# A change to a kernel

A Trainium2 kernel in Tile for eight cores. Each change is traced through the code before it is run; then its result is given, and at the end why.

## The inputs

From the reference program:

~~~python
kernel_name = 'mk_seq_preln_d2_jaxref_r8_6f1332'
~~~

The reference program's inputs, by name, type and shape, before any split over the cores:

~~~text
L0_attn_x: bfloat16 [16, 256, 128]
L0_attn_w_qkv: bfloat16 [384, 128]
L0_attn_w_o: bfloat16 [128, 128]
L0_ffn_wf: bfloat16 [128, 128]
L0_ffn_uf: bfloat16 [128, 128]
L0_ffn_bf: bfloat16 [128]
L0_ffn_wi: bfloat16 [128, 128]
L0_ffn_ui: bfloat16 [128, 128]
L0_ffn_bi: bfloat16 [128]
L0_ffn_wc: bfloat16 [128, 128]
L0_ffn_uc: bfloat16 [128, 128]
L0_ffn_bc: bfloat16 [128]
L0_ffn_wo: bfloat16 [128, 128]
L0_ffn_uo: bfloat16 [128, 128]
L0_ffn_bo: bfloat16 [128]
L0_ffn_in_c: bfloat16 [128]
L1_attn_Wq: bfloat16 [128, 128]
L1_attn_Wk: bfloat16 [128, 128]
L1_attn_Wv: bfloat16 [128, 128]
L1_attn_Wo: bfloat16 [128, 128]
L1_ffn_gate_w: bfloat16 [64, 128]
L1_ffn_gate_bias: bfloat16 [64]
L1_ffn_We_gate: bfloat16 [64, 128, 64]
L1_ffn_We_up: bfloat16 [64, 128, 64]
L1_ffn_We_down: bfloat16 [64, 64, 128]
L1_ffn_Ws_gate: bfloat16 [128, 64]
L1_ffn_Ws_up: bfloat16 [128, 64]
L1_ffn_Ws_down: bfloat16 [64, 128]
~~~

## The kernel

This version passes the check below. Parts that the changes do not touch are left out, as marked.

~~~python
import numpy as np
import concourse.bass as bass
from concourse import mybir
from concourse.masks import make_identity
F32, BF, FP = mybir.dt.float32, mybir.dt.bfloat16, mybir.dt.float16
AF, ALU, AX = mybir.ActivationFunctionType, mybir.AluOpType, mybir.AxisListType
GROUPS = [list(range(8))]
EPS = 1e-5
def input_shard_spec():
    return {}
def _positions():
    eps = float(np.finfo(np.float32).eps)
    idx = np.arange(256, dtype=np.float32)
    scale = (1.0 / (10000.0 ** (np.arange(0, 8, 2, dtype=np.float32) / 8) + eps)).astype(np.float32)
# ... lines 15 to 20 stand in the diff
    mm = nc.tensor.matmul
    with (
        tc.sbuf_pool(name="const", bufs=1) as cp,
        tc.sbuf_pool(name="work", bufs=1) as wp,
        tc.sbuf_pool(name="loop", bufs=3) as lp,
        tc.psum_pool(name="psum", bufs=1) as pp,
    ):
        def bank(k, shape, dt, name):
            return pp.tile(shape, dt, name=name, offset=2048 * k)
        def after(dma, inst, why):
            tc.add_manual_dep(
                dma.ins, inst.ins.name,
                mybir.DependencyInfo(mybir.DependencyClass.Sync, mybir.DependencyReason.DATA), reason=why,
            )
        with tc.manual_schedule(engines={mybir.EngineType.PE, mybir.EngineType.Activation, mybir.EngineType.DVE}):
            x = ins["L0_attn_x"]
            raw = cp.tile([128, 10, 128], BF, name="raw")
            W = {n: i for i, n in enumerate(("wv", "wo0", "wi", "wf", "wc", "ui", "uf", "uc", "wo", "uo"))}
            nc.scalar.dma_start(out=raw[:, 0, :], in_=ins["L0_attn_w_qkv"][256:384, :])
            nc.scalar.dma_start(out=raw[:, 1, :], in_=ins["L0_attn_w_o"][:, :])
            pid = nc.sync.partition_id()
            xo = cp.tile([128, 4, 128], BF, name="xo")
            xs = cp.tile([128, 4, 128], BF, name="xs")
            nc.sync.dma_start(
                out=xo[:].rearrange("p (b i) d -> p b (i d)", b=2),
                in_=x[bass.ds(pid * 2, 2), :, :].rearrange("b (p i) d -> p b (i d)", i=2),
            )
            for j in range(4):
                nc.sync.dma_start(out=xs[:, j, :], in_=x[4 * j : 4 * j + 4, bass.ds(pid * 32, 32), :])
            rows = cp.tile([1, 4, 128], BF, name="rows")
            for i, k in enumerate(("bi", "bf", "bc")):
                nc.sync.dma_start(out=rows[:, i, :], in_=ins["L0_ffn_" + k][:].unsqueeze(0))
            inc = cp.tile([128, 1], BF, name="inc")
            nc.sync.dma_start(out=inc[:], in_=ins["L0_ffn_in_c"][:].unsqueeze(1))
            for k in ("wo", "uo"):
                nc.sync.dma_start(out=raw[:, W[k], :], in_=ins["L0_ffn_" + k][:, :])
            gwr = cp.tile([64, 128], BF, name="gwr")
            nc.sync.dma_start(out=gwr[:], in_=ins["L1_ffn_gate_w"][:, :])
            nc.sync.dma_start(out=rows[:, 3, :], in_=ins["L0_ffn_bo"][:].unsqueeze(0))
            sqkvo = cp.tile([128, 4, 128], BF, name="sqkvo")
            for i, k in enumerate(("Wq", "Wk", "Wv", "Wo")):
                nc.sync.dma_start(out=sqkvo[:, i, :], in_=ins["L1_attn_" + k][:, :])
            gbias = cp.tile([128, 64], BF, name="gbias")
            nc.sync.dma_start(out=gbias[:], in_=ins["L1_ffn_gate_bias"][:].unsqueeze(0).broadcast_to([128, 64]))
            wsg = cp.tile([128, 2, 64], BF, name="wsg")
            nc.sync.dma_start(out=wsg[:, 0, :], in_=ins["L1_ffn_Ws_gate"][:, :])
            nc.sync.dma_start(out=wsg[:, 1, :], in_=ins["L1_ffn_Ws_up"][:, :])
            wsd = cp.tile([64, 128], BF, name="wsd")
            nc.sync.dma_start(out=wsd[:], in_=ins["L1_ffn_Ws_down"][:, :])
            epst = cp.tile([128, 1], F32, name="epst")
            nc.vector.memset(epst[:], EPS)
            warm = cp.tile([128, 2], F32, name="warm")
# ... lines 73 to 93 left out
            def rstd(rs, mv, sl, name):
                n = sl.stop - sl.start
                ve = wp.tile([128, n], F32, name="ve_" + name)
                nc.gpsimd.tensor_scalar(out=ve[:], in0=mv[:, sl, 1], scalar1=EPS, scalar2=1.0, op0=ALU.add, op1=ALU.mult)
                nc.gpsimd.tensor_tensor(rs[:, sl], ve[:], mhalf[:, 0:n], op=ALU.pow)
# ... lines 99 to 102 left out
            def center(dst, src, mv, rs, i):
                nc.vector.tensor_scalar(
                    out=dst, in0=src, scalar1=mv[:, i, 0:1], scalar2=rs[:, i : i + 1], op0=ALU.subtract, op1=ALU.mult
                )
            gp = bank(5, [128, 2], F32, "gp")
# ... lines 108 to 141 left out
            with tc.collective(replica_groups=GROUPS, shared_outs=[vall[:]], sems=1) as cc:
                (rs_,) = cc.sems
                cc.remote_dma_broadcast_einops(vall[:], umine[:], remote_sem=rs_, repeat="R p f -> S p R f")
# ... lines 145 to 219 left out
            wg = cp.tile([128, 64, 64], BF, name="wg")
            wu = cp.tile([128, 64, 64], BF, name="wu")
            wd = cp.tile([128, 16, 2, 128], BF, name="wd")
# ... lines 223 to 238 left out
            tri = cp.tile([128, 128], BF, name="tri")
# ... lines 240 to 294 left out
            PF = {
# ... lines 296 to 299 left out
            AFl = {
# ... lines 301 to 303 left out
            DF = {
# ... lines 305 to 308 left out
            def run(table, t):
                for f, *a in table.get(t, ()):
                    f(*a)
                    if f is f_ag:
                        rstd(rs2, mv2, slice(a[0], a[0] + 1), f"2{a[0]}")
            run(DF, -1)
            for t in range(16):
                gv = gview(t // 4)[:, t % 4, :, :]
                for s, n in enumerate(("ui", "uf", "uc")):
                    mm(gv[:, s, :], wT[n + "v"][:], pv[:, 0, :], start=False, stop=(t == 0), skip_group_check=True)
                    if t:
                        mm(gv[:, s, :], wT[n + "w"][:], pv[:, 1, :], start=False, stop=True, skip_group_check=True)
                run(PF, t)
                nc.scalar.activation(st[:, 0:3, :], gv[:, 0:3, :], AF.Tanh)
                run(AFl, t)
                pv = lp.tile([128, 2, 32], FP, name="pv", tag="pv")
                nc.vector.scalar_tensor_tensor(
                    out=pv[:], in0=st[:, 0:2, :], scalar=1.0, in1=st[:, 2:4, :], op0=ALU.add, op1=ALU.mult
                )
                if t < 15:
                    st = lp.tile([128, 4, 32], F32, name="st", tag="st")
                    nc.vector.scalar_tensor_tensor(
                        out=st[:, 3, :], in0=pv[:, 1, :], scalar=0.5, in1=pv[:, 0, :], op0=ALU.mult, op1=ALU.add
                    )
                run(DF, t)
            cT = wp.tile([128, 2, 8, 32], FP, name="cT")
            with tc.collective(replica_groups=GROUPS, shared_outs=[cT[:]], sems=1) as cc:
                (rs_,) = cc.sems
                cc.remote_dma_broadcast_einops(cT[:], pv[:], remote_sem=rs_, repeat="R p v f -> S p v R f")
# ... lines 338 to 340 left out
            x2 = wp.tile([128, 4, 128], F32, name="x2")
            h = wp.tile([128, 4, 128], F32, name="h")
            mv3 = wp.tile([128, 4, 2], F32, name="mv3")
            rs3 = wp.tile([128, 4], F32, name="rs3")
            xn3 = wp.tile([128, 4, 128], FP, name="xn3")
            xT3 = wp.tile([128, 2, 256], FP, name="xT3")
            qT = wp.tile([128, 2, 256], FP, name="qT")
            kM = wp.tile([128, 2, 4, 256], FP, name="kM")
            tp3, PQ, V = {}, {}, {}
            st3 = wp.tile([128, 4, 6], F32, name="st3")
            def A_hp(i):
                for v, n in enumerate(("uov", "uow")):
                    mm(hv(i), cTf[:, v, i % 2 : 256 : 2], wT[n][:], start=False, stop=(v == 1), skip_group_check=True)
            def A_h(i):
                return nc.scalar.activation(h[:, i, :], hv(i), AF.Tanh)
            def A_x2(i):
                nc.vector.tensor_add(x2[:, i, :], x1[:, i, :], h[:, i, :])
            def A_bn(i):
# ... lines 359 to 366 stand in the diff
                else:
                    PQ[b] = bank(6, [128, 512], F32, "pq1")
# ... lines 369 to 378 stand in the diff
                if eng == "a":
                    nc.scalar.copy(dst, tp3[b][:])
                else:
                    nc.vector.tensor_copy(dst, tp3[b][:])
            def A_qk(b):
                for w in (1, 0):
                    mm(PQ[b][:, 256 * w : 256 * w + 256], sqkvo[:, w, :], xT3[:, b, :], start=False, stop=True, skip_group_check=True)
            def A_vv(b):
# ... lines 387 to 394 stand in the diff
                else:
                    nc.vector.tensor_scalar(
                        out=kM[:, b, j, :], in0=PQ[b][:, 256:512], scalar1=kmask[:, j : j + 1], scalar2=None, op0=ALU.mult
                    )
            def A_v(b, eng):
                src = V[b][:].rearrange("p q (h d) -> p q h d", h=16)
                if eng == "a":
# ... lines 402 to 430 stand in the diff
                    O[b] = bank(7 - b, [128, 2, 16, 9], F32, f"O{b}")
                o = O[b]
                for a in range(2):
                    hh = 4 * (2 * gpair + a) + j
                    mm(o[:, 0, hh, :], P[u][:, a, 0:128], va[:, b, 0, hh, :], start=True, stop=True, skip_group_check=True)
                    mm(o[:, 1, hh, :], P[u][:, a, 128:256], va[:, b, 0, hh, :], start=True, stop=False, skip_group_check=True)
                    mm(o[:, 1, hh, :], P[u][:, a, 256:384], va[:, b, 1, hh, :], start=False, stop=True, skip_group_check=True)
            x3 = wp.tile([128, 4, 128], F32, name="x3")
            mv4 = wp.tile([128, 4, 2], F32, name="mv4")
            rs4 = wp.tile([128, 4], F32, name="rs4")
            xn4 = wp.tile([128, 4, 128], F32, name="xn4")
            xT4 = wp.tile([128, 4, 128], BF, name="xT4")
            xT4f = wp.tile([128, 4, 128], F32, name="xT4f")
            cwd = [nc.dram_tensor(f"cwd{b}", [64, 256], BF) for b in range(2)]
            cwb = [cp.tile([128, 16, 256], BF, name=f"cwb{b}") for b in range(2)]
            Q = [{}, {}]
            def tile1(b, name, shape, dt=F32):
                Q[b][name] = wp.tile(shape, dt, name=f"{name}{b}")
# ... lines 449 to 457 stand in the diff
                    rec[:].rearrange("p q h -> p (q h)").unsqueeze(2).broadcast_to([128, 32, 8]),
                )
            def p_tpo(b):
                Q[b]["tpo"] = bank(7 - b, [128, 2, 128], FP, f"tpo{b}")
                for q in range(2):
                    nc.tensor.transpose(Q[b]["tpo"][:, q, :], Q[b]["on"][:, q, :], idh[:])
            def p_onT(b, eng):
                dst = tile1(b, "onT", [128, 256], FP)[:]
                src = Q[b]["tpo"][:].rearrange("p q t -> p (q t)")
                if eng == "a":
                    nc.scalar.copy(dst, src)
                else:
                    nc.vector.tensor_copy(dst, src)
            def p_ao(b):
                Q[b]["ao"] = bank(7 - b, [128, 2, 128], F32, f"ao{b}")
                for q in range(2):
                    mm(Q[b]["ao"][:, q, :], Q[b]["onT"][:, q:256:2], sqkvo[:, 3, :], start=True, stop=True)
            def p_x3(b):
                nc.vector.tensor_add(x3[:, two(b), :], Q[b]["ao"][:], x2[:, two(b), :])
            def p_ln(b):
                st4 = tile1(b, "st4", [128, 2, 6])
                for q in range(2):
# ... lines 480 to 486 stand in the diff
            def p_tq(b):
                Q[b]["tq"] = bank(7 - b, [128, 2, 128], F32, f"tq{b}")
                for q in range(2):
                    nc.tensor.transpose(Q[b]["tq"][:, q, :], xn4[:, 2 * b + q, :], idf[:])
            def p_xTf(b):
                nc.vector.tensor_copy(xT4f[:, two(b), :], Q[b]["tq"][:])
            def p_xT(b, eng):
                if eng == "a":
                    nc.scalar.copy(xT4[:, two(b), :], Q[b]["tq"][:])
                else:
                    nc.vector.tensor_copy(xT4[:, two(b), :], Q[b]["tq"][:])
            def r_lg(b):
                Q[b]["lg"] = bank(7 - b, [128, 2, 64], F32, f"lg{b}")
                for q in range(2):
                    mm(Q[b]["lg"][:, q, :], xT4f[:, 2 * b + q, :], gwT[:], start=True, stop=True)
            def r_th(b):
                nc.scalar.activation(tile1(b, "th", [128, 2, 64])[:], Q[b]["lg"][:], AF.Tanh, scale=0.5)
            def r_sc(b):
                sc = tile1(b, "sc", [128, 2, 64])
                nc.vector.tensor_scalar(out=sc[:], in0=Q[b]["th"][:], scalar1=0.5, scalar2=0.5, op0=ALU.mult, op1=ALU.add)
                nc.vector.tensor_add(tile1(b, "sb", [128, 2, 64])[:], sc[:], gbias[:].unsqueeze(1).broadcast_to([128, 2, 64]))
            def r_max(b, q):
                if q == 0:
                    tile1(b, "m8", [128, 16, 8])
                for gq in range(8):
                    nc.vector.max(out=Q[b]["m8"][:, 8 * q + gq, :], in_=Q[b]["sb"][:, q, 8 * gq : 8 * gq + 8])
            def r_grp(b):
                m8 = Q[b]["m8"]
                gs = tile1(b, "gs", [128, 2, 8])
                nc.vector.tensor_add(gs[:].rearrange("p q g -> p (q g)"), m8[:, :, 0], m8[:, :, 1])
                g8 = tile1(b, "g8", [128, 2, 8])
                pen = tile1(b, "pen", [128, 2, 8])
# ... lines 519 to 524 left out
            def r_mk(b):
                nc.vector.tensor_tensor(
                    tile1(b, "mk", [128, 2, 64])[:].rearrange("p q (g e) -> p (q g) e", g=8),
                    Q[b]["sb"][:].rearrange("p q (g e) -> p (q g) e", g=8),
                    Q[b]["pen"][:].rearrange("p q g -> p (q g)").unsqueeze(2).broadcast_to([128, 16, 8]),
                    op=ALU.add,
                )
            def r_top(b):
                t8 = tile1(b, "t8", [128, 2, 8])
                mr = tile1(b, "mr", [128, 2, 64])
                mk = Q[b]["mk"]
                for q in range(2):
                    nc.vector.max(out=t8[:, q, :], in_=mk[:, q, :])
                for q in range(2):
                    nc.vector.match_replace(out=mr[:, q, :], in_to_replace=t8[:, q, :], in_values=mk[:, q, :], imm_value=1e30)
            def r_sel(b):
                wsel = tile1(b, "wsel", [128, 2, 64])
                ssum = tile1(b, "ssum", [128, 2])
                for q in range(2):
                    nc.vector.scalar_tensor_tensor(
                        out=wsel[:, q, :], in0=Q[b]["mr"][:, q, :], scalar=1e29, in1=Q[b]["sc"][:, q, :], op0=ALU.is_ge,
                        op1=ALU.mult, accum_out=ssum[:, q : q + 1],
                    )
            def r_sum(b):
                rsum = tile1(b, "rsum", [128, 2])
                nc.vector.tensor_scalar(out=rsum[:], in0=Q[b]["ssum"][:], scalar1=1e-20, scalar2=None, op0=ALU.add)
                nc.vector.reciprocal(rsum[:], rsum[:])
            def r_cw(b):
                cw = tile1(b, "cw", [128, 2, 64], BF)
                for q in range(2):
                    nc.vector.tensor_scalar(
                        out=cw[:, q, :], in0=Q[b]["wsel"][:, q, :], scalar1=Q[b]["rsum"][:, q : q + 1], scalar2=2.5,
                        op0=ALU.mult, op1=ALU.mult,
                    )
            def r_tcw(b):
                Q[b]["tcw"] = bank(7 - b, [64, 2, 128], BF, f"tcw{b}")
                for q in range(2):
                    nc.tensor.transpose(Q[b]["tcw"][:, q, :], Q[b]["cw"][:, q, :], idb[:])
            def r_out(b):
                cwT = tile1(b, "cwT", [64, 256], BF)
                nc.vector.tensor_copy(cwT[:], Q[b]["tcw"][:].rearrange("p q t -> p (q t)"))
                nc.sync.dma_start(out=cwd[b][:, :], in_=cwT[:])
                src = cwd[b][:, :].rearrange("(q e) t -> e q t", e=4)
                for c in range(2):
                    for e in range(4):
                        nc.sync.dma_start(
# ... lines 571 to 685 stand in the diff
                with tc.collective(replica_groups=GROUPS, shared_outs=[oall[b][:]], sems=1) as cc:
                    (rs_,) = cc.sems
                    cc.remote_dma_broadcast_einops(oall[b][:], om[:].rearrange("p q d -> p (q d)"), remote_sem=rs_, repeat="R p f -> S p R f")
                    cc.wait_inc(rs_, 16, acquire=[oall[b][:]])
# ... lines 690 to 745 stand in the diff
~~~

## The check

Each version is built for the chip and then run in the instruction-level simulator with its race detector on. The run must end, and the outputs must be finite and agree with the reference within bounds. A version can fail by a data race, a semaphore race, a deadlock, NaN or inf, wrong values, a read of memory that it has not written, or a refusal by the build. The simulator fills memory that was never written with NaN and refuses most reads of bytes that still belong to an earlier tile. Tile gives a tile its slot at its first write; tiles of one tag take their slots in the order in which the code first writes them, while other ready work may be reordered; a deadlock over slots is found when the kernel is built.

## Change 1, to the kernel above

~~~diff
--- before.py
+++ after.py
@@ -15,6 +15,73 @@
     ang = (idx[:, None] * scale[None, :]).astype(np.float32)
     pos = np.stack([np.sin(ang), np.cos(ang)], axis=-1).reshape(256, 8)
     return np.ascontiguousarray(np.tile(pos.T, (16, 1))).astype(np.float32)
+class Plan:
+    AFTER = {"PE": 190, "ACT": 110, "DVE": 100, "POOL": 100, "DMA": 60}
+    def __init__(self):
+        self.eng, self.dep, self.fn, self.bias = [], [], [], []
+        self.users, self.last = {}, {}
+    def op(self, eng, fn, deps=(), ps=(), bias=0):
+        k = len(self.eng)
+        dep = set(deps)
+        for t in ps:
+            dep |= t["war"]
+            t["users"].add(k)
+        self.eng.append(eng)
+        self.dep.append(dep)
+        self.fn.append(fn)
+        self.bias.append(bias)
+        return k
+    def tile(self, *banks):
+        war = set()
+        for b in banks:
+            war |= self.last[b]["users"] if b in self.last else set()
+        t = {"war": war, "users": set()}
+        for b in banks:
+            self.last[b] = t
+        return t
+    def run(self, emit=True):
+        n = len(self.eng)
+        best = [min(e.values()) for e in self.eng]
+        out = [[] for _ in range(n)]
+        for k in range(n):
+            for d in self.dep[k]:
+                out[d].append(k)
+        rank = [0] * n
+        for k in reversed(range(n)):
+            rank[k] = best[k] + max((rank[j] + 100 for j in out[k]), default=0) + self.bias[k]
+        missing = [len(d) for d in self.dep]
+        ready = [0] * n
+        free = {}
+        pend = {k for k in range(n) if missing[k] == 0}
+        start, end, chosen = {}, {}, {}
+        now = 0
+        while pend:
+            took = False
+            for k in sorted(pend, key=lambda k: (-rank[k], k)):
+                if ready[k] > now:
+                    continue
+                for e in sorted(self.eng[k], key=lambda e: self.eng[k][e]):
+                    if free.get(e, 0) <= now:
+                        start[k], end[k], chosen[k] = now, now + self.eng[k][e], e
+                        free[e] = end[k]
+                        pend.discard(k)
+                        for j in out[k]:
+                            missing[j] -= 1
+                            ready[j] = max(ready[j], end[k] + self.AFTER[e])
+                            if missing[j] == 0:
+                                pend.add(j)
+                        took = True
+                        break
+                if took:
+                    break
+            if not took:
+                times = [t for t in free.values() if t > now] + [ready[k] for k in pend if ready[k] > now]
+                now = min(times)
+        order = sorted(range(n), key=lambda k: (start[k], k))
+        if emit:
+            for k in order:
+                self.fn[k](chosen[k])
+        return order, start, end, chosen
 def kernel(tc, ins, outs):
     nc = tc.nc
     out = outs[0]
@@ -359,8 +426,6 @@
                 nc.vector.bn_stats(out=st3[:, i, :], in_=x2[:, i, :])
             def A_ag(i):
                 nc.vector.bn_aggr(out=mv3[:, i, :], in_=st3[:, i, :])
-                if i % 2:
-                    rstd(rs3, mv3, slice(i - 1, i + 1), f"3{i}")
             def A_pos(b):
                 if b == 0:
                     PQ[b] = bank(0, [128, 512], F32, "pq0")
@@ -369,10 +434,10 @@
                 for w in (1, 0):
                     mm(PQ[b][:, 256 * w : 256 * w + 256], idh[:], posT[:], start=(w == 1), stop=False, skip_group_check=True)
             def A_xn(i):
+                center(xn3[:, i, :], x2[:, i, :], mv3, rs3, i)
+            def A_tp(i):
                 if i % 2 == 0:
                     tp3[i // 2] = bank(6 + i // 2, [128, 2, 128], FP, f"tp3{i}")
-                center(xn3[:, i, :], x2[:, i, :], mv3, rs3, i)
-            def A_tp(i):
                 nc.tensor.transpose(tp3[i // 2][:, i % 2, :], xn3[:, i, :], idh[:])
             def A_xT(b, eng):
                 dst = xT3[:, b, :].rearrange("c (p i) -> c i p", i=2)
@@ -387,8 +452,11 @@
                 V[b] = bank(1 if b == 0 else 6, [128, 2, 128], F32, f"v{b}")
                 for q in range(2):
                     mm(V[b][:, q, :], xT3[:, b, 128 * q : 128 * q + 128], sqkvo[:, 2, :], start=True, stop=True, skip_group_check=True)
-            def A_q(b):
-                nc.vector.tensor_copy(qT[:, b, :], PQ[b][:, 0:256])
+            def A_q(b, eng):
+                if eng == "a":
+                    nc.scalar.copy(qT[:, b, :], PQ[b][:, 0:256])
+                else:
+                    nc.vector.tensor_copy(qT[:, b, :], PQ[b][:, 0:256])
             def A_k(b, j, eng):
                 if eng == "a":
                     nc.scalar.activation(kM[:, b, j, :], PQ[b][:, 256:512], AF.Copy, scale=kmask[:, j : j + 1])
@@ -402,29 +470,29 @@
                     nc.scalar.copy(va[:, b, :, :, 0:8], src)
                 else:
                     nc.vector.tensor_copy(va[:, b, :, :, 0:8], src)
+            sslot = [1, 2, 1, 2] + [(u + 2) % 3 for u in range(4, 16)]
             units = [(b, j, gpair) for b in range(2) for j in range(4) for gpair in range(2)]
             S, P, O = {}, {}, {}
             def B_s(u):
                 b, j, gpair = units[u]
-                S[u] = bank(2 * ((u + 1) % 3), [128, 2, 512], F32, f"S{u}")
+                S[u] = bank(2 * sslot[u], [128, 2, 512], F32, f"S{u}")
                 for c in range(2):
                     for a in range(2):
                         r = slice(32 * (2 * gpair + a), 32 * (2 * gpair + a) + 32)
                         cols, q0 = (slice(0, 256), 0) if c == 0 else (slice(256, 384), 128)
                         mm(S[u][:, a, cols], kM[r, b, j, 128 * c : 128 * c + 128], qT[r, b, q0:], start=True, stop=True)
             def B_e(u):
-                P[u] = lp.tile([128, 2, 384], BF, name="P", tag="P", bufs=6)
+                P[u] = lp.tile([128, 2, 384], BF, name="P", tag="P", bufs=12)
                 nc.scalar.activation(P[u][:], S[u][:, :, 0:384], AF.Exp, scale=float(128.0**-0.5))
-            def B_m(u):
-                for a in range(2):
-                    dg = P[u][:, a, :].rearrange("p (c q) -> p c q", c=3)[:, 0:3:2, :]
-                    if a:
-                        nc.gpsimd.affine_select(
-                            out=dg, in_=dg, pattern=[[0, 2], [1, 128]], compare_op=ALU.is_ge, fill=0.0, base=0,
-                            channel_multiplier=-1,
-                        )
-                    else:
-                        nc.vector.tensor_tensor(dg, dg, tri[:].unsqueeze(1).broadcast_to([128, 2, 128]), op=ALU.min)
+            def B_m(u, a, eng):
+                dg = P[u][:, a, :].rearrange("p (c q) -> p c q", c=3)[:, 0:3:2, :]
+                if eng == "POOL":
+                    nc.gpsimd.affine_select(
+                        out=dg, in_=dg, pattern=[[0, 2], [1, 128]], compare_op=ALU.is_ge, fill=0.0, base=0,
+                        channel_multiplier=-1,
+                    )
+                else:
+                    nc.vector.tensor_tensor(dg, dg, tri[:].unsqueeze(1).broadcast_to([128, 2, 128]), op=ALU.min)
             def B_o(u):
                 b, j, gpair = units[u]
                 if b not in O:
@@ -449,9 +517,10 @@
                 return Q[b][name]
             def two(b):
                 return slice(2 * b, 2 * b + 2)
+            def p_rec(b):
+                nc.vector.reciprocal(tile1(b, "rec", [128, 2, 16])[:], O[b][:, :, :, 8])
             def p_on(b):
-                rec = tile1(b, "rec", [128, 2, 16])
-                nc.vector.reciprocal(rec[:], O[b][:, :, :, 8])
+                rec = Q[b]["rec"]
                 nc.vector.tensor_mul(
                     tile1(b, "on", [128, 2, 128], FP)[:].rearrange("p q (h d) -> p (q h) d", d=8),
                     O[b][:].rearrange("p q h d -> p (q h) d")[:, :, 0:8],
@@ -480,7 +549,6 @@
                     nc.vector.bn_stats(out=st4[:, q, :], in_=x3[:, 2 * b + q, :])
                 for q in range(2):
                     nc.vector.bn_aggr(out=mv4[:, 2 * b + q, :], in_=st4[:, q, :])
-                rstd(rs4, mv4, two(b), f"4{b}")
             def p_xn(b):
                 for q in range(2):
                     center(xn4[:, 2 * b + q, :], x3[:, 2 * b + q, :], mv4, rs4, 2 * b + q)
@@ -571,115 +639,53 @@
                             out=cwb[b][32 * e : 32 * e + 32, 8 * c : 8 * c + 8, :],
                             in_=src[e, 8 * c : 8 * c + 8, :].unsqueeze(0).broadcast_to([32, 8, 256]),
                         )
-            A_pos(0)
-            for i in range(4):
-                A_hp(i)
-            h0 = A_h(0)
-            after(
-                nc.sync.dma_start(
-                    out=wd[:].rearrange("p q s h -> p q (s h)"),
-                    in_=ins["L1_ffn_We_down"][:, :, :].rearrange("(q e) (f s) h -> (e f) q (s h)", e=4, s=2),
-                ),
-                h0, "after the second exchange",
-            )
-            for i in range(1, 4):
-                A_h(i)
-            A_x2(0)
-            A_x2(1)
-            A_bn(0)
-            A_bn(1)
-            A_ag(0)
-            A_ag(1)
-            A_x2(2)
-            A_x2(3)
-            A_bn(2)
-            A_bn(3)
-            A_ag(2)
-            A_ag(3)
-            for i in range(2):
-                A_xn(i)
-                A_tp(i)
-            A_xT(0, "a")
-            A_qk(0)
-            A_k(0, 0, "a")
-            A_q(0)
-            B_s(0)
-            B_s(1)
-            A_vv(0)
-            A_k(0, 1, "v")
-            A_v(0, "v")
-            A_k(0, 2, "v")
-            A_k(0, 3, "v")
-            PF = {
-                0: [(A_tp, 2), (A_tp, 3), (A_pos, 1)], 2: [(A_qk, 1)], 7: [(A_vv, 1)],
-                10: [(p_tpo, 0)], 11: [(p_ao, 0)], 14: [(p_tq, 0)], 15: [(r_lg, 0)],
-            }
-            DF = {
-                -1: [(A_xn, 2), (A_xn, 3)], 1: [(A_xT, 1, "v")], 2: [(A_q, 1)], 3: [(A_k, 1, 0, "v")], 4: [(A_k, 1, 1, "v")],
-                5: [(A_k, 1, 2, "v")], 6: [(A_k, 1, 3, "v")], 7: [(A_v, 1, "v")],
-                9: [(p_on, 0)], 10: [(p_onT, 0, "v")], 11: [(p_x3, 0), (p_ln, 0)], 13: [(p_xn, 0)],
-                14: [(p_xTf, 0), (p_xT, 0, "v")],
-            }
-            run(DF, -1)
-            for u in range(16):
-                B_e(u)
-                if u + 2 < 16:
-                    B_s(u + 2)
-                run(PF, u)
-                run(DF, u)
-                B_m(u)
-                if u:
-                    B_o(u - 1)
             oall = [cp.tile([128, 8, 256], BF, name=f"oall{b}") for b in range(2)]
             T, T2, y = {}, {}, {}
             def xf(b):
                 return xT4[:, 2 * b : 2 * b + 2, :].rearrange("p a t -> p (a t)")
-            turn = [4]
-            def gu(n):
-                t = [bank((turn[0] + k) % 6, [128, n], F32, f"gu{turn[0] + k}") for k in range(2)]
-                turn[0] += 2
-                return t
-            def shared(b):
-                Gp, Up = gu(256)
-                mm(Gp[0:64, :], wsg[:, 0, :], xf(b), start=True, stop=True)
-                mm(Up[0:64, :], wsg[:, 1, :], xf(b), start=True, stop=True)
-                Ss = tile1(b, "Ss", [64, 256], BF)
-                nc.scalar.activation(Ss[:], Gp[0:64, :], AF.Silu)
-                Q[b]["Us"] = Up
-            def shared_t(b):
-                nc.vector.tensor_mul(tile1(b, "Ts", [64, 256], BF)[:], Q[b]["Us"][0:64, :], Q[b]["Ss"][:])
-            def shared_y(b):
-                y[b] = bank(7 - b, [128, 2, 128], F32, f"y{b}")
-                for q in range(2):
-                    mm(y[b][:, q, :], Q[b]["Ts"][:, q * 128 : q * 128 + 128], wsd[:], start=(q == 0), stop=False, skip_group_check=True)
-            SG, UU = {}, {}
-            def C_up(n):
+            SG, UU, GP, UP = {}, {}, {}, {}
+            gbank = {}
+            def X_gate(n, b, width):
+                GP[n] = bank(gbank[n][0], [128, width], F32, f"gp{n}")
+                C_mm(n, GP[n], wg, wsg[:, 0, :], b)
+            def X_up(n, b, width):
+                UP[n] = bank(gbank[n][1], [128, width], F32, f"up{n}")
+                C_mm(n, UP[n], wu, wsg[:, 1, :], b)
+            def C_mm(n, dst, w, ws, b):
+                if n >= 32:
+                    mm(dst[0:64, :], ws, xf(b), start=True, stop=True)
+                    return
+                wq = w[:, 4 * (n % 16) : 4 * (n % 16) + 4, :].rearrange("p e f -> p (e f)")
+                for k in range(2):
+                    mm(dst[:, 256 * k : 256 * k + 256], wq[:, k:256:2], xf(b), start=True, stop=True)
+            def C_silu(n):
+                SG[n] = lp.tile([128, 512], BF, name="Sg", tag="Sg", bufs=12)
+                nc.scalar.activation(SG[n][:], GP[n][:], AF.Silu)
+            def C_ev(n):
+                UU[n] = lp.tile([128, 512], BF, name="U", tag="U", bufs=12)
+                nc.scalar.copy(UU[n][:], UP[n][:])
+            def C_t(n, eng):
+                T[n] = lp.tile([128, 2, 256], BF, name="T", tag="T", bufs=24)
+                e = nc.gpsimd if eng == "POOL" else nc.vector
+                e.tensor_mul(T[n][:].rearrange("p k t -> p (k t)"), (UU[n] if n in UU else UP[n])[:], SG[n][:])
+            def C_w(n, eng):
                 b, i = divmod(n, 16)
-                Gp, Up = gu(512)
-                for w, dst in ((wg, Gp), (wu, Up)):
-                    wq = w[:, 4 * i : 4 * i + 4, :].rearrange("p e f -> p (e f)")
-                    for k in range(2):
-                        mm(dst[:, 256 * k : 256 * k + 256], wq[:, k:256:2], xf(b), start=True, stop=True)
-                SG[n] = lp.tile([128, 512], BF, name="Sg", tag="Sg", bufs=6)
-                nc.scalar.activation(SG[n][:], Gp[:], AF.Silu)
-                UU[n] = Up
-                if n in onact:
-                    UU[n] = lp.tile([128, 512], BF, name="U", tag="U", bufs=6)
-                    nc.scalar.copy(UU[n][:], Up[:])
-            def C_t(n):
-                T[n] = lp.tile([128, 2, 256], BF, name="T", tag="T", bufs=17)
-                eng = nc.gpsimd if n in onpool else nc.vector
-                eng.tensor_mul(T[n][:].rearrange("p k t -> p (k t)"), UU[n][:], SG[n][:])
-            def C_w(n):
-                b, i = divmod(n, 16)
-                T2[n] = lp.tile([128, 2, 256], BF, name="T2", tag="T2", bufs=10)
-                eng = nc.gpsimd if n % 2 == 0 and n < 31 else nc.vector
-                eng.tensor_mul(T2[n][:], T[n][:], cwb[b][:, i, :].unsqueeze(1).broadcast_to([128, 2, 256]))
+                T2[n] = lp.tile([128, 2, 256], BF, name="T2", tag="T2", bufs=20)
+                e = nc.gpsimd if eng == "POOL" else nc.vector
+                e.tensor_mul(T2[n][:], T[n][:], cwb[b][:, i, :].unsqueeze(1).broadcast_to([128, 2, 256]))
             def C_down(n):
                 b, i = divmod(n, 16)
                 for k in range(2):
                     for q in range(2):
                         mm(y[b][:, q, :], T2[n][:, k, q * 128 : q * 128 + 128], wd[:, i, k, :], start=False, stop=(i == 15 and k == 1), skip_group_check=True)
+            def shared_silu(b):
+                nc.scalar.activation(tile1(b, "Ss", [64, 256], BF)[:], GP[32 + b][0:64, :], AF.Silu)
+            def shared_t(b):
+                nc.vector.tensor_mul(tile1(b, "Ts", [64, 256], BF)[:], UP[32 + b][0:64, :], Q[b]["Ss"][:])
+            def shared_y(b):
+                y[b] = bank(7 - b, [128, 2, 128], F32, f"y{b}")
+                for q in range(2):
+                    mm(y[b][:, q, :], Q[b]["Ts"][:, q * 128 : q * 128 + 128], wsd[:], start=(q == 0), stop=False, skip_group_check=True)
             def store(b):
                 om = wp.tile([128, 2, 128], BF, name=f"om{b}")
                 nc.vector.tensor_add(om[:], y[b][:], x3[:, 2 * b : 2 * b + 2, :])
@@ -690,56 +696,129 @@
                 nc.sync.dma_start(
                     out=out[:, :, :].rearrange("(r b) (p i) d -> b p r (i d)", b=2, i=2)[b], in_=oall[b][:]
                 )
-            onact = {n for n in range(32) if n % 8 in (0, 2, 4, 6, 7)}
-            onpool = {0, 2, 4, 6, 8}
-            PF = {
-                3: [(r_tcw, 0)], 4: [(shared_y, 0)], 5: [(p_tq, 1)], 6: [(r_lg, 1)],
-                12: [(r_tcw, 1)], 14: [(shared, 1)], 16: [(shared_y, 1)],
-            }
-            AFl = {5: [(p_xT, 1, "a")], 6: [(r_th, 1)]}
-            DF = {
-                -1: [(r_sc, 0), (r_max, 0, 0), (r_max, 0, 1), (p_on, 1)],
-                0: [(r_grp, 0), (shared_t, 0), (r_mk, 0)], 1: [(r_top, 0)], 2: [(r_sel, 0), (r_sum, 0), (r_cw, 0), (p_x3, 1)],
-                3: [(r_out, 0), (p_ln, 1)], 4: [(p_xn, 1)], 5: [(p_xTf, 1)], 7: [(r_sc, 1), (r_max, 1, 0)],
-                8: [(r_max, 1, 1), (r_grp, 1)], 9: [(r_mk, 1), (r_top, 1)], 10: [(r_sel, 1), (r_sum, 1)],
-                11: [(r_cw, 1)], 12: [(r_out, 1)], 15: [(shared_t, 1)],
-            }
-            shared(0)
-            r_th(0)
-            B_o(15)
-            run(DF, -1)
-            nw = nd = 0
-            for n in range(32):
-                C_up(n)
-                if n == 2:
-                    p_tpo(1)
-                    p_onT(1, "a")
-                    p_ao(1)
-                run(PF, n)
-                run(AFl, n)
-                if n == 2:
-                    run(DF, 0)
-                    C_t(0)
-                    run(DF, 1)
-                    C_t(1)
-                if n >= 2:
-                    run(DF, n)
-                    C_t(n)
-                wt = max(0, min(n - 1, -(-(n - 9) * 32 // 22)))
-                while nw < wt:
-                    C_w(nw)
-                    nw += 1
-                while nd < wt - 5:
-                    C_down(nd)
-                    nd += 1
-                    if nd == 16:
-                        store(0)
-            while nd < 32:
-                if nw < 32:
-                    C_w(nw)
-                    nw += 1
-                C_down(nd)
-                nd += 1
-                if nd == 16:
-                    store(0)
-            store(1)
+            pl = Plan()
+            op, tile = pl.op, pl.tile
+            def first_h():
+                i = A_h(0)
+                after(
+                    nc.sync.dma_start(
+                        out=wd[:].rearrange("p q s h -> p q (s h)"),
+                        in_=ins["L1_ffn_We_down"][:, :, :].rearrange("(q e) (f s) h -> (e f) q (s h)", e=4, s=2),
+                    ),
+                    i, "after the second exchange",
+                )
+            hpt = [tile(4), tile(5)]
+            hpo = [[op({"PE": 214}, lambda e, i=i: A_hp(i), ps=[hpt[i // 2]]) for i in (2 * b, 2 * b + 1)] for b in range(2)]
+            x2o, rso = [], []
+            for i in range(4):
+                ho = op({"ACT": 158}, (lambda e: first_h()) if i == 0 else (lambda e, i=i: A_h(i)), hpo[i // 2], [hpt[i // 2]])
+                xo_ = op({"DVE": 202}, lambda e, i=i: A_x2(i), [ho])
+                x2o.append(xo_)
+            for b in range(2):
+                bn = [op({"DVE": 202}, lambda e, i=i: A_bn(i), [x2o[i]]) for i in (2 * b, 2 * b + 1)]
+                ag = [op({"DVE": 75}, lambda e, i=2 * b + q: A_ag(i), [bn[q]]) for q in range(2)]
+                rso.append(op({"POOL": 975}, lambda e, b=b: rstd(rs3, mv3, two(b), f"3{b}"), ag))
+            kmo, qo, vo, So, Eo, Mo, Oo = {}, {}, {}, {}, {}, {}, {}
+            pqt, O_t = [tile(0), None], [None, None]
+            def qkv(b):
+                tpt = tile(6 + b)
+                if b == 1:
+                    pqt[1] = tile(6)
+                po = op({"PE": 430}, lambda e: A_pos(b), ps=[pqt[b]])
+                xn = [op({"DVE": 256}, lambda e, i=i: A_xn(i), [rso[b]]) for i in (2 * b, 2 * b + 1)]
+                tp = [op({"PE": 107}, lambda e, i=2 * b + q: A_tp(i), [xn[q]] + ([] if q == 0 else [xn[0]]), [tpt]) for q in range(2)]
+                xt = op({"ACT": 264} if b == 0 else {"DVE": 331}, lambda e: A_xT(b, "a" if e == "ACT" else "v"), tp, [tpt])
+                qk = op({"PE": 430}, lambda e: A_qk(b), [xt, po], [pqt[b]])
+                for j in range(4):
+                    en = {"ACT": 358} if (b, j) in ((0, 0),) else {"DVE": 392}
+                    kmo[b, j] = op(en, lambda e, j=j: A_k(b, j, "a" if e == "ACT" else "v"), [qk], [pqt[b]])
+                qo[b] = op({"DVE": 331}, lambda e: A_q(b, "v"), [qk], [pqt[b]])
+                vt_ = tile(1) if b == 0 else tile(6)
+                vv = op({"PE": 216}, lambda e: A_vv(b), [xt], [vt_])
+                vo[b] = op({"DVE": 331}, lambda e: A_v(b, "v"), [vv], [vt_])
+            qkv(0)
+            qkv(1)
+            O_t[0] = tile(7)
+            vlast = 0
+            for u in range(16):
+                b, j, gpair = units[u]
+                k = sslot[u]
+                st_ = tile(2 * k, 2 * k + 1)
+                So[u] = op({"PE": 420}, lambda e, u=u: B_s(u), [kmo[b, j], qo[b]] + ([So[u - 1]] if u else []), [st_])
+                Eo[u] = op({"ACT": 691}, lambda e, u=u: B_e(u), [So[u]] + ([Eo[u - 1]] if u else []), [st_])
+                ms = [op({"DVE": 202, "POOL": 351}, lambda e, u=u, a=a: B_m(u, a, e), [Eo[u]]) for a in range(2)]
+                if u == 8:
+                    O_t[1] = tile(6)
+                Oo[u] = op({"PE": 250}, lambda e, u=u: B_o(u), ms + [vo[b]], [O_t[b]])
+            load = op({"ACT": 1377}, lambda e: nc.scalar.activation(warm[:, 0:1], epst[:], AF.Silu), [Eo[15]])
+            xTo, cwo = [], []
+            def post(b):
+                B = 7 - b
+                rec = op({"DVE": 265}, lambda e: p_rec(b), [Oo[u] for u in range(8 * b, 8 * b + 8)], [O_t[b]])
+                on = op({"DVE": 335}, lambda e: p_on(b), [rec], [O_t[b]])
+                t = tile(B)
+                tp = op({"PE": 216}, lambda e: p_tpo(b), [on], [t])
+                onT = op({"DVE": 198} if b == 0 else {"DVE": 198, "ACT": 264}, lambda e: p_onT(b, "a" if e == "ACT" else "v"), [tp], [t])
+                t = tile(B)
+                ao = op({"PE": 216}, lambda e: p_ao(b), [onT], [t])
+                x3o = op({"DVE": 335}, lambda e: p_x3(b), [ao, x2o[2 * b], x2o[2 * b + 1]], [t])
+                ln = op({"DVE": 560}, lambda e: p_ln(b), [x3o])
+                rs = op({"POOL": 975}, lambda e: rstd(rs4, mv4, two(b), f"4{b}"), [ln])
+                xn = op({"DVE": 512}, lambda e: p_xn(b), [rs])
+                t = tile(B)
+                tq = op({"PE": 430}, lambda e: p_tq(b), [xn], [t])
+                xTo.append(op({"DVE": 331, "ACT": 264} if b else {"DVE": 331}, lambda e: p_xT(b, "a" if e == "ACT" else "v"), [tq], [t]))
+                xTf = op({"DVE": 331}, lambda e: p_xTf(b), [tq], [t])
+                t = tile(B)
+                lg = op({"PE": 430}, lambda e: r_lg(b), [xTf], [t])
+                th = op({"ACT": 158}, lambda e: r_th(b), [lg], [t])
+                sc = op({"DVE": 460}, lambda e: r_sc(b), [th])
+                m0 = op({"DVE": 616}, lambda e: r_max(b, 0), [sc])
+                m1 = op({"DVE": 616}, lambda e: r_max(b, 1), [m0])
+                gr = op({"DVE": 700}, lambda e: r_grp(b), [m1])
+                mk = op({"DVE": 202}, lambda e: r_mk(b), [gr])
+                tp8 = op({"DVE": 540}, lambda e: r_top(b), [mk])
+                sel = op({"DVE": 270}, lambda e: r_sel(b), [tp8])
+                sm = op({"DVE": 280}, lambda e: r_sum(b), [sel])
+                cw = op({"DVE": 326}, lambda e: r_cw(b), [sm])
+                t = tile(B)
+                tc_ = op({"PE": 216}, lambda e: r_tcw(b), [cw], [t])
+                ou = op({"DVE": 198}, lambda e: r_out(b), [tc_], [t])
+                d = op({"DMA": 4300}, lambda e: None, [ou])
+                cwo.append([d, op({"DMA": 1500}, lambda e: None, [d])])
+            post(0)
+            post(1)
+            onact = {n for n in range(32) if n % 8 in (0, 2, 4, 6)}
+            seq = [32] + list(range(16)) + [33] + list(range(16, 32))
+            To, Wo_ = {}, {}
+            nb = 4
+            sy = [None, None]
+            yt = [None, None]
+            dn = []
+            for n in seq:
+                sh = n >= 32
+                b = n - 32 if sh else n // 16
+                gbank[n] = (nb % 6, (nb + 1) % 6)
+                gt, ut = tile(nb % 6), tile((nb + 1) % 6)
+                nb += 2
+                w = 256 if sh else 512
+                g_ = op({"PE": 130 if sh else 264}, lambda e, n=n, b=b, w=w: X_gate(n, b, w), [xTo[b]], [gt])
+                u_ = op({"PE": 130 if sh else 264}, lambda e, n=n, b=b, w=w: X_up(n, b, w), [xTo[b]], [ut])
+                if sh:
+                    si = op({"ACT": 264}, lambda e, b=b: shared_silu(b), [g_, load], [gt])
+                    ts = op({"DVE": 335}, lambda e, b=b: shared_t(b), [si, u_], [ut])
+                    yt[b] = tile(7 - b)
+                    sy[b] = op({"PE": 140}, lambda e, b=b: shared_y(b), [ts], [yt[b]])
+                    continue
+                si = op({"ACT": 478}, lambda e, n=n: C_silu(n), [g_, load] + ([To[n - 10]] if n >= 10 else []), [gt])
+                old = [Wo_[n - 18]] if n >= 18 else []
+                if n in onact:
+                    ev = op({"ACT": 478}, lambda e, n=n: C_ev(n), [u_], [ut])
+                    To[n] = op({"DVE": 335} if n > 10 else {"DVE": 335, "POOL": 1107}, lambda e, n=n: C_t(n, e), [si, ev] + old)
+                else:
+                    To[n] = op({"DVE": 602}, lambda e, n=n: C_t(n, e), [si, u_] + old, [ut])
+                Wo_[n] = op({"DVE": 335, "POOL": 1107}, lambda e, n=n: C_w(n, e), [To[n], cwo[b][(n % 16) // 8]] + ([dn[n - 16]] if n >= 16 else []))
+                dn.append(op({"PE": 264}, lambda e, n=n: C_down(n), [Wo_[n], sy[b]], [yt[b]]))
+                if n % 16 == 15:
+                    op({"DVE": 335}, lambda e, b=b: store(b), dn[16 * b : 16 * b + 16], [yt[b]])
+            pl.run()
~~~

### Trace

1. Hunks in order.
 - Class `Plan`: a host-side list scheduler. It emits each op's function in order of modelled start.
 - `A_ag` loses its `rstd`. `A_tp` now creates `tp3` (banks 6/7). `A_q` gains an engine argument.
 - `sslot` places S on bank pairs. P goes from 6 to 12 bufs. `B_m` is split per half and engine.
 - `p_rec` leaves `p_on`. `p_ln` loses its `rstd`.
 - The hand-written order, `gu`, `shared` and `C_up` are removed. New are `X_gate`, `X_up`, `C_mm`, `C_silu`, `C_ev`, `shared_silu` and engine arguments for `C_t`/`C_w`. Tags: Sg 12, U 12, T 24, T2 20.
 - The plan graph and `pl.run()` replace the loops. No semaphore is named.

2. `Plan.run` terminates. `rank` goes backwards over k, so every dependency must have a smaller index. The forward-looking ones are `To[n - 10]`, `Wo_[n - 18]` and `dn[n - 16]`. `seq` visits 0..15, then 33, then 16..31, and shared items `continue` before `dn.append`, so `dn[m]` is block m. If nothing is taken, each pending op is either not ready or its engine is busy, so `times` is non-empty. All five keys exist in `AFTER`. A start order with positive durations is a topological order of the graph. Tile then derives real dependencies from emission order, so the question is whether every read has a plan edge.

3. `war` is computed when `tile()` is called, so a user registered later would be missed. Bank 6: `tpt` of b=0 gets its tp and xt in `qkv(0)`; `pqt[1] = tile(6)` follows in `qkv(1)`; `vt_` comes after po, qk, the four k and q are registered; `O_t[1] = tile(6)` at u=8 follows vv and vo. Bank 7: `tpt` of b=1, then `O_t[0]` after `qkv(1)`. `post(b)` takes each new `tile(B)` after the last user of the previous one, and `yt[b]` follows `tc_` and `ou`. No bank user is missed.

4. S slots: u=0..3 use pairs 2/3, 4/5, 2/3, 4/5. u=4 gives (4+2)%3=0, banks 0/1, whose `last` entries are `pqt[0]` and V0, both complete. u=13 takes 0/1, u=14 takes 2/3, u=15 takes 4/5. The first gate takes bank 4 and waits for `Eo[15]`; block 0 takes banks 0/1 after E13; block 1 takes 2/3 after E14. The bank of `hv(i)` is left out. S0 depends through k, qk, tp and xn on `rso[0]`, a 975 ns op, while hp and h need no such wait, so they start first whichever bank is used.

5. Can `A_tp(1)` be emitted before `A_tp(0)`, which creates `tp3`? Its deps are xn[1] and xn[0], not tp[0]. With equal ranks, xn[0] wins by index and DVE is serial, so tp[0] is ready earlier. If PE is busy until both are ready, equal ranks again choose the smaller index. The extra `[xn[0]]` closes it.

6. Moved `rstd`: the plan has `rstd(rs3, mv3, two(b), f"3{b}")` after both `ag`, and xn depends on `rso[b]`. For layer 4, `rs` follows `ln` and xn follows `rs`. Names ve_30, ve_31, ve_40, ve_41 do not collide with the printed `2{a}` names. `p_rec` writes `Q[b]["rec"]` from all eight `Oo` of b, and `p_on` follows.

7. Late binding: loop lambdas bind `u=u`, `a=a`, `n=n`, `b=b`, `w=w`; those in `qkv` and `post` use the function's own b and bind j. The local names `tile`, `op` and `load` replace nothing that the printed closures read.

8. Attention edges: So needs `kmo[b, j]` and `qo[b]`; Eo needs So; both masks need Eo; Oo needs both masks and `vo[b]`. `A_pos` starts the bank once and `A_qk` follows through `po`, so it accumulates. In `B_o` each start=True/False pair lies within one call, and PE is manually scheduled, so another start=True cannot fall between. The Trainium skill's PSUM page says a start clears the bank's bits but not its data, so finished columns survive.

9. Does POOL ever touch PSUM? `C_t` reads `UU[n] if n in UU else UP[n]`. POOL is offered only where `n in onact` and n ≤ 10, that is 0, 2, 4, 6, 8, 10, and `ev` precedes. Odd n is DVE only. `C_w` and `B_m` use SBUF alone. Legal under the PSUM page's rule that GpSimd cannot reach PSUM.

10. FFN edges: gate and up need `xTo[b]`; silu needs the gate; T needs silu and ev or up; T2 needs T and the cwb op, emitted after `r_out`; down needs T2 and `sy[b]`. Shared: `GP[32+b][0:64]` is written by `C_mm` with n ≥ 32, and only those 64 partitions are read. Every producer precedes its reader.

11. Slot deadlock. Emission order is topological, so a cycle would need more live tiles than bufs at an emission.
 - T: `To[n]` needs `Wo_[n-18]`, so about 18 live plus skipped ones, against 24.
 - T2: `dn[n-16]` gives about 16 against 20.
 - Sg: `To[n-10]` gives about 10, plus a skew bounded by the three gate bank pairs, against 12. An unemitted To[m] also holds back si[m+10].
 - U: even n only. Away from the shared blocks, u[n] waits on the odd T three blocks earlier through its bank, so roughly eight against 12.
 - P: E12 would need twelve undone O. O0 waits for xt of b=1 and v of b=0, both early and highly ranked, while E12 lies over 9 µs after E0.

 Exceeding a count slightly would still be a wait rather than a cycle, because the freeing reader depends only on older work. The exact order cannot be run by hand; a small doubt remains.

12. `C_down` sets stop on i=15, and the plan does not chain the downs, so 15 may precede 14. The PSUM page says `last_mm` has no observable effect, and `skip_group_check=True` is given. `shared_y` opens the bank with one start at q=0; q=1 finds cleared bits. Addition in another order changes only rounding.

13. Space: P +6×1536 = 9216, Sg and U +6144 each, T +7168, T2 +10240: 38912 bytes. Loop tags then hold about 88 KB; wg, wu, wd, cwb and oall another 49152 bytes. The printed rest looks near 50 KB, about 187 KB against roughly 208 KiB. The left-out tiles prevent an exact sum.

14. Stores: `store(0)` needs dn[0..15]. `store(1)` needs dn[16..31], each behind dn[n-16], and a rank tie goes to the smaller index, so both collectives keep one order on every core. A store delayed by its low rank costs time only.

15. Forecast: no missing edge was found. The riskiest new accesses are the freely ordered T/T2 slots over DVE and POOL, closed by `old = [Wo_[n - 18]]` and `dn[n - 16]` against 24 and 20 bufs. Remaining risks are a slot cycle and unseen space. A pass is expected.

Verdict before the run: it passes the check (chance of passing: 77 in 100).

### Result

The version passed the check.

## Why change 1 passed

A near version deadlocked:

~~~text
concourse.bass_interp.DeadlockException: Deadlock detected!
Tile T_1495 (needed by I-1496, InstTensorTensor from kernel.py::670) is waiting for a slot of tag 'T' (without tag= or offset=, a tile's tag is its name) of pool 'loop' (bufs=24); all of that tag's slots are held by T_1109, T_1117, T_1129, T_1136, T_1168, T_1192, T_1254, T_1313, T_1331, T_1343, T_1367, T_1379, T_1387, T_1396, T_1403, T_1408, T_1423, T_1433, T_1445, T_1455, T_1462, T_1470, T_1478, T_1487.
If the tiles on a line above must be live at the same time, raise bufs= for their tag or give some of them another tag.
[cut]
~~~

From that version to this one:

~~~diff
--- before.py
+++ after.py
@@ -811,13 +811,14 @@
                     sy[b] = op({"PE": 140}, lambda e, b=b: shared_y(b), [ts], [yt[b]])
                     continue
-                si = op({"ACT": 478}, lambda e, n=n: C_silu(n), [g_, load], [gt])
+                si = op({"ACT": 478}, lambda e, n=n: C_silu(n), [g_, load] + ([To[n - 10]] if n >= 10 else []), [gt])
+                old = [Wo_[n - 18]] if n >= 18 else []
                 if n in onact:
                     ev = op({"ACT": 478}, lambda e, n=n: C_ev(n), [u_], [ut])
-                    To[n] = op({"DVE": 335} if n > 10 else {"DVE": 335, "POOL": 1107}, lambda e, n=n: C_t(n, e), [si, ev])
-                else:
-                    To[n] = op({"DVE": 602}, lambda e, n=n: C_t(n, e), [si, u_], [ut])
-                Wo_[n] = op({"DVE": 335, "POOL": 1107}, lambda e, n=n: C_w(n, e), [To[n], cwo[b][(n % 16) // 8]])
-            for b in range(2):
-                ds = [op({"PE": 264}, lambda e, n=n: C_down(n), [Wo_[n], sy[b]], [yt[b]]) for n in range(16 * b, 16 * b + 16)]
-                op({"DVE": 335}, lambda e, b=b: store(b), ds, [yt[b]])
+                    To[n] = op({"DVE": 335} if n > 10 else {"DVE": 335, "POOL": 1107}, lambda e, n=n: C_t(n, e), [si, ev] + old)
+                else:
+                    To[n] = op({"DVE": 602}, lambda e, n=n: C_t(n, e), [si, u_] + old, [ut])
+                Wo_[n] = op({"DVE": 335, "POOL": 1107}, lambda e, n=n: C_w(n, e), [To[n], cwo[b][(n % 16) // 8]] + ([dn[n - 16]] if n >= 16 else []))
+                dn.append(op({"PE": 264}, lambda e, n=n: C_down(n), [Wo_[n], sy[b]], [yt[b]]))
+                if n % 16 == 15:
+                    op({"DVE": 335}, lambda e, b=b: store(b), dn[16 * b : 16 * b + 16], [yt[b]])
             pl.run()
~~~

The likeliest break was a slot cycle on tag `T` in pool `loop`. `pl.run()` emits ops by modelled start time. PE, Activation and DVE, the engines named in `tc.manual_schedule`, then run their ops in that order, so a tile that needs a slot deadlocks the build if only a later op on the same engine, or work that waits on one, frees it.

In the near version `C_t` had no edge limiting how far it could run ahead of `C_w`. Its message shows a 25th tile, `T_1495`, waiting while all 24 slots of `T` were held. Likely the `C_w` ops that would free them stood later on the same engines, or waited on work that did.

Here `old = [Wo_[n - 18]] if n >= 18 else []` is added to `To[n]`, so `C_t(n)` is emitted only after `C_w(n - 18)`. Blocks n and n - 18 can then never both have a T and no emitted `C_w`, so of the 32 blocks at most 18 are in that state at once, against 24 slots. In the same way `[dn[n - 16]]` holds back `C_w` against its 20 slots of `T2`, and `[To[n - 10]]` holds back `C_silu` against 12 of `Sg`. The downs had to be created inside the loop for `dn[n - 16]` to exist.

The rule comes from the message and the statement of the check: a tile gets its slot at first write, and a cycle over slots is found at build. The edges are in the code.

On a chip. No chip run of this version is shown, and a pass in the simulator leaves that open.

The trace in hindsight. Step 11 decided it: it found the three new edges and compared each with its `bufs`. One phrase there is false: exceeding a count "would still be a wait rather than a cycle". The near version's emission was also topological in its plan, and its `T` tile, one over 24, ended in a deadlock, because the freeing reader can stand later in the same engine's queue. The "about" counts in step 11 were estimates, not a run of the scheduler. The edges give hard ceilings of 18 for T, 16 for T2 and 10 for Sg, so the allowances there for skipped blocks and skew were not needed. The U bound there was argued from the banks, and the P bound from timing. Step 4 left the bank of `hv(i)` open, although `hpt = [tile(4), tile(5)]` declares banks 4 and 5 in the plan. Step 13's total rested on left-out tiles. The pass settles both doubts, slots and space, for the build.

To carry over. When a host-side scheduler chooses the emission order of pooled Tile tiles, check for each tag with more tiles than `bufs` that the live tiles fit: the safe way is an edge from an older tile's last reader to a newer tile's first writer, at a distance that fits `bufs`; a topological order alone does not prevent a slot deadlock.
